# A change to a kernel

A Trainium2 kernel in raw Bass. Each change is traced through the code before it is run; then its result is given, and at the end why.

## The inputs

From the reference program:

~~~python
kernel_name = 'mk_seq_postln_d1_jaxref_r8_549e9b'
_drawn_inputs = setup_inputs
def setup_inputs(seed: int=0):
    np.random.seed(seed)
    _w = jnp.asarray
    def _L0_attn_setup():
        import jax, jax.numpy as jnp
        import numpy as np
        HEAD_NUM = 16
        NEG_BIG = 1000000.0
        key = jax.random.key(seed)
        ks = jax.random.split(key, 5)
        E = 128
        B, S = (1, 512)
        x = jax.random.normal(ks[0], (B, S, E), dtype=jnp.float32)
        W1 = jax.random.normal(ks[1], (E, 3 * E), dtype=jnp.float32) * (1.0 / np.sqrt(E))
        b1 = jax.random.normal(ks[2], (3 * E,), dtype=jnp.float32) * 0.02
        Wp = jax.random.normal(ks[3], (E, E), dtype=jnp.float32) * (1.0 / np.sqrt(E))
        bp = jax.random.normal(ks[4], (E,), dtype=jnp.float32) * 0.02
        return {'x': x, 'W1': W1, 'b1': b1, 'Wp': Wp, 'bp': bp}
    _L0_attn_in = _L0_attn_setup()
    def _L0_ffn_setup():
        import jax, jax.numpy as jnp
        import numpy as np
        DIM = 128
        def _reference_tuple_inner(x, W_r, W_k, W_v, mu_r, mu_k):
            B, T, C = x.shape
            x_prev = jnp.concatenate([jnp.zeros((B, 1, C), x.dtype), x[:, :-1, :]], axis=1)
            xr = mu_r * x + (1.0 - mu_r) * x_prev
            xk = mu_k * x + (1.0 - mu_k) * x_prev
            r = jax.nn.sigmoid(jnp.einsum('btc,dc->btd', xr, W_r))
            k = jnp.einsum('btc,dc->btd', xk, W_k)
            k_act = jnp.square(jax.nn.relu(k))
            out = r * jnp.einsum('btc,dc->btd', k_act, W_v)
            new_state = x[:, -1, :]
            return (out, new_state)
        key = jax.random.key(seed)
        ks = jax.random.split(key, 6)
        B, T, C = (8, 256, DIM)
        x = jax.random.normal(ks[0], (B, T, C), dtype=jnp.float32)
        s = 1.0 / np.sqrt(C)
        W_r = jax.random.uniform(ks[1], (C, C), jnp.float32, -s, s)
        W_k = jax.random.uniform(ks[2], (C, C), jnp.float32, -s, s)
        W_v = jax.random.uniform(ks[3], (C, C), jnp.float32, -s, s)
        mu_r = jax.random.uniform(ks[4], (C,), jnp.float32)
        mu_k = jax.random.uniform(ks[5], (C,), jnp.float32)
        return {'x': x, 'W_r': W_r, 'W_k': W_k, 'W_v': W_v, 'mu_r': mu_r, 'mu_k': mu_k}
    _L0_ffn_in = _L0_ffn_setup()
    _d = {'L0_attn_x': _L0_attn_in['x'], 'L0_attn_W1': _L0_attn_in['W1'], 'L0_attn_b1': _L0_attn_in['b1'], 'L0_attn_Wp': _L0_attn_in['Wp'], 'L0_attn_bp': _L0_attn_in['bp'], 'L0_ffn_W_r': _L0_ffn_in['W_r'], 'L0_ffn_W_k': _L0_ffn_in['W_k'], 'L0_ffn_W_v': _L0_ffn_in['W_v'], 'L0_ffn_mu_r': _L0_ffn_in['mu_r'], 'L0_ffn_mu_k': _L0_ffn_in['mu_k']}
    _x0 = _d['L0_attn_x']
    _d['L0_attn_x'] = jax.random.normal(jax.random.fold_in(jax.random.key(seed), 1), (16, 512, 128), dtype=_x0.dtype)
    del _x0
    return _d
def setup_inputs(seed=0):
    import zlib
    import numpy as np
    out = dict(_drawn_inputs(seed))
    spreads = {}
    factors = {'L0_attn_b1': 3.065, 'L0_attn_bp': 2.784, 'L0_ffn_W_r': 3.182, 'L0_ffn_mu_r': 6.298}
    for name, (base, spread) in spreads.items():
        noise = np.random.default_rng([zlib.crc32(name.encode()), seed]).standard_normal(out[name].shape)
        drawn = base * np.exp(spread * noise) if base else spread * noise
        out[name] = jnp.asarray(drawn.astype(out[name].dtype))
    for name, factor in factors.items():
        out[name] = (out[name] * factor).astype(out[name].dtype)
    return out
~~~

## The kernel

This version passes the check below. Parts that the changes do not touch are left out, as marked.

~~~python
from contextlib import ExitStack
import concourse.bass as bass
from concourse import mybir
F32 = mybir.dt.float32
BF16 = mybir.dt.bfloat16
ACT = mybir.ActivationFunctionType
ALU = mybir.AluOpType
AX_X = mybir.AxisListType.X
P = 128
BATCH, SEQ, E = 16, 512, 128
HEADS, DH = 16, 8
PAIRS = HEADS // 2
BLK = 128
SQUARE = 32
SQUARES = SEQ // SQUARE
# ... lines 16 to 18 left out
TT = SEQ // P
CHUNKS = 5
GROUPS = 2 * CHUNKS
BANKS = 3
QUARTET = 4
# ... lines 24 to 47 left out
def bank(n):
    return n % BANKS
def bank_free(n):
    return n - BANKS + 1
def active(stage, b):
    return 0 <= b + OFFSET[stage] < BATCH
def before(stage, b):
    return min(max(b + OFFSET[stage], 0), BATCH)
# ... lines 56 to 62 left out
    return 1 if (use, n) in EARLY_OPS else 0
# ... lines 64 to 82 left out
        for _, use, n in uses:
# ... lines 84 to 88 left out
def exp_chunk(c, i):
    if c == CHUNKS - 1:
        return [(i - i % 2 + j, i % 2, 2, SEQ // 2 * j, SEQ // 2) for j in range(2)]
    head = (c // 2 + i) % 2
    if c % 2 == 0:
        return [(i, head, 0, 0, SEQ)]
    return [(i, head, 1, 0, SEQ - BLK), (i, head, 3, SEQ - BLK, BLK)]
# ... lines 96 to 102 left out
def block_program(nc, x, xT_in, W1, columns, Wp, bp, Wff, consts, out):
    with ExitStack() as ctx:
# ... lines 105 to 108 left out
        def sem(name):
            return ctx.enter_context(nc.semaphore(name))
# ... lines 111 to 115 left out
        wffT = sb("wffT", [E, 3, E])
        value_weights = sb("value_weights", [E, E])
# ... lines 118 to 122 left out
        mus = scalars[:, 3:5]
# ... lines 124 to 130 left out
        vop = sb("vop", [P, 2, TT, PAIRS, 2, 4 * DH])
# ... lines 132 to 134 left out
        probs = sb("probs", [P, 2, QUARTET, SEQ])
        osum = sb("osum", [P, 2, SEQ])
        turned = sb("turned", [P, SQUARES, 2, 2, DH])
        inv = sb("inv", [P, 2, SQUARES, 2])
        attn = sb("attn", [P, SQUARES, 2, 2, DH])
        attnT = sb("attnT", [E, SEQ])
# ... lines 141 to 143 left out
        stats = sb("stats", [P, 2, TT, 6])
        moments = sb("moments", [P, 2, TT, 2])
        vareps = sb("vareps", [P, 2, TT])
        rstd = sb("rstd", [P, 2, TT])
        shift = sb("shift", [P, TT])
        h = sb("h", [P, 2, TT, E])
        hT = sb("hT", [P, SEQ + 1])
        step_d = sb("step_d", [P, SEQ])
        scaled = sb("scaled", [P, SEQ])
        mixed = sb("mixed", [P, 2, SEQ])
        krelu = sb("krelu", [P, SEQ])
        ksq = sb("ksq", [P, SEQ])
        gate = sb("gate", [P, SEQ])
        gated = sb("gated", [P, SEQ])
        z = sb("z", [P, TT, E])
        result = sb("result", [P, TT, E])
# ... lines 160 to 166 left out
        tps = ps("tps", [P, BANKS, SEQ])
        sps = ps("sps", [P, BANKS, SEQ])
        ops = ps("ops", [P, SEQ])
# ... lines 170 to 194 left out
        s_reduced = sem("s_reduced")
        max_turned = sem("max_turned")
        max_high = sem("max_high")
        max_split = sem("max_split")
        max_out = sem("max_out")
        max_in = [sem("max_in0"), sem("max_in1")]
# ... lines 201 to 206 stand in the diff
        inv_done = sem("inv_done")
        attn_done = sem("attn_done")
        attnT_done = sem("attnT_done")
        xbias_done = sem("xbias_done")
        stats_done = sem("stats_done")
# ... lines 212 to 215 left out
        step_done = sem("step_done")
        scaled_done = sem("scaled_done")
        mixed_done = sem("mixed_done")
        ksq_done = sem("ksq_done")
        z_done = sem("z_done")
        stats2_done = sem("stats2_done")
        moments2_done = sem("moments2_done")
        vareps2_done = sem("vareps2_done")
        rstd2_done = sem("rstd2_done")
        product2_done = sem("product2_done")
        shift2_done = sem("shift2_done")
# ... lines 227 to 233 stand in the diff
        gate_written = sem("gate_written")
        gate_copied = sem("gate_copied")
        value_written = sem("value_written")
        gated_done = sem("gated_done")
        def wait(eng, semaphore, value):
            if value > 0:
                eng.wait_ge(semaphore, value)
        def is_written(eng, use, n, taken=None):
            if 0 <= n < BATCH and spare_bank(use, n) != taken:
                eng.wait_ge(spare_written[spare_bank(use, n)], COUNTS[use, n] + 1)
        def is_read(eng, use, n, taken=None):
            if 0 <= n < BATCH and spare_bank(use, n) != taken:
                eng.wait_ge(spare_read[spare_bank(use, n)], COUNTS[use, n] + 1)
# ... lines 247 to 249 left out
        def max_bank(n):
            if n >= 4 * GROUPS:
                return sps[:, bank(n), :]
            side = (4 * GROUPS - 1 - n) // BANKS % 2
            return (sps, tps)[side][:, bank(n), :]
        def run_steps(step):
            for b in range(FIRST_STEP, LAST_STEP + 1):
                step(b)
        block = ctx.enter_context(nc.Block())
        LAST = BATCH - 1
        HALF = SEQ // 2
        first_banks = [spare, sps[:, 1]]
        gate_banks = [tps[:, 0], tps[:, 1]]
        value_banks = [tps[:, 2], sps[:, 2]]
        def tiles_of(half):
            return range(2 * half, 2 * half + 2)
        def load_operand(queue, par, half, qk_i, hh):
            prs = slice(QUARTET * half, QUARTET * half + QUARTET)
            r = HROWS * hh
            queue.dma_start((qop, kop)[qk_i][r:r + TERMS, par, prs, :],
                            d_parts[par, qk_i, hh, prs].rearrange("p d s n -> (d s) p n")).then_inc(ops_in[half], 16)
        def parts_apart(w):
# ... lines 272 to 274 left out
        def _(sp):
# ... lines 276 to 279 left out
            sp.dma_start(wffT[:], Wff).then_inc(weights_in, 16)
# ... lines 281 to 295 left out
            def step(b):
                par, other = b % 2, 1 - b % 2
                if active("D", b):
                    wait(sp, xbias_done, before("D", b))
                    sp.dma_start(xres[:], x[b + OFFSET["D"]].rearrange("(t p) e -> p t e", p=P)).then_inc(xres_in, 16)
                if active("S", b):
                    wait(sp, parts_out, 48 * before("S", b))
                    wait(sp, t_done, 4 * GROUPS * before("T", b))
                    wait(sp, s_done, 4 * GROUPS * before("S", b))
# ... lines 305 to 324 left out
                elif active("A", b):
# ... lines 326 to 333 left out
                    if active("T", b):
                        wait(sp, t_done, 4 * GROUPS * before("T", b) + 4 * CHUNKS)
                    if active("S", b):
                        wait(sp, s_done, 4 * GROUPS * before("S", b) + 2 * GROUPS)
# ... lines 338 to 342 left out
                if active("F", b) and before("F", b) < LAST:
                    wait(sp, result_done, before("F", b) + 1)
                    sp.dma_start(out[b + OFFSET["F"]].rearrange("(t p) e -> p t e", p=P), result[:]).then_inc(stored, 16)
            run_steps(step)
            for half in range(2):
                sp.wait_ge(finish["result"], half + 1)
                sp.dma_start(out[LAST].rearrange("(t p) e -> p t e", p=P)[:, 2 * half:2 * half + 2],
                             last_result[:, 2 * half:2 * half + 2, :]).then_inc(stored, 16)
            sp.wait_ge(stored, 16 * (BATCH + 1))
        @block.tensor
        def _(pe):
# ... lines 354 to 360 left out
            def tokens_by_weights(spare, tokensT, weights):
                for t in range(TT):
                    last = nc.tensor.matmul(spare[:, P * t:P * t + P], tokensT[:, P * t:P * t + P], weights,
                                            start=True, stop=True)
                return last
# ... lines 366 to 370 left out
            def spare_use(use, n):
                k, par = spare_bank(use, n), n % 2
# ... lines 373 to 381 left out
                elif use == "project":
                    wait(pe, attnT_done, n + 1)
# ... lines 384 to 390 left out
                elif use == "key":
                    wait(pe, mixed_done, 2 * n + 1)
                    last = nc.tensor.matmul(spare[:], wffT[:, 1, :], mixed[:, 1, :], start=True, stop=True)
                elif use == "gate":
                    wait(pe, mixed_done, 2 * n + 2)
                    last = tokens_by_weights(spare, mixed[:, 0, :], wffT[:, 0, :])
                elif use == "value":
                    wait(pe, ksq_done, n + 1)
                    last = tokens_by_weights(spare, ksq, value_weights[:])
                last.then_inc(spare_written[k], 1)
            def t_chunks(batch, g, i):
                n, par = 4 * GROUPS * batch + 4 * g + i, batch % 2
# ... lines 403 to 408 left out
                wait(pe, exp_done, bank_free(n + 1))
                if n == 0:
                    wait(pe, s_reduced, 4 * GROUPS - BANKS)
                chunks = [exp_chunk(c, i), exp_chunk(c, i + 1)]
                for j in range(len(chunks[0])):
                    for k in range(2):
                        t, hh, a, off, w = chunks[k][j]
# ... lines 416 to 422 left out
            def s_masks(batch, g, i):
                n = 4 * GROUPS * batch + 4 * g + i
                half, c = divmod(g, CHUNKS)
                wait(pe, s_reduced, n + 1 - 2 * BANKS + 1 if batch == 0 else bank_free(n + 1))
# ... lines 427 to 440 left out
            def s_chunks(batch, g, i):
                n, par = 4 * GROUPS * batch + 4 * g + i, batch % 2
# ... lines 443 to 446 left out
                for j, (a, off, w) in enumerate(blocks):
                    for k in range(2):
                        pair = QUARTET * half + i + k
                        for hh in range(2):
                            r = slice(HROWS * hh, HROWS * hh + TERMS)
                            out = HROWS * half_of(i + k, hh)
                            last = nc.tensor.matmul(max_bank(n + k)[out:out + QBLK, off:off + w],
                                                    qop[r, par, pair, QBLK * a:QBLK * a + QBLK],
                                                    kop[r, par, pair, 0:w], start=False,
# ... lines 456 to 461 stand in the diff
                if c == 0:
                    wait(pe, o_copied, 2 * batch + half)
                    if half == 0:
                        is_read(pe, "v1", batch)
                        if batch == 0:
                            for use, n in EARLY_OPS:
                                is_read(pe, use, n)
                wait(pe, masked, GROUPS * batch + g + 1)
# ... lines 470 to 472 left out
                for k in range(per_pair):
                    for t in range(QUARTET):
                        _, hh, j, i = by_pair[per_pair * t + k]
                        _, _, a, off, w = exp_chunk(c, i)[j]
# ... lines 477 to 480 left out
                last.then_inc(pv_done, 1)
            def step(b):
                if b == 1 - OFFSET["A"]:
                    setup_rest()
                for g in range(GROUPS):
                    tb, tg = late(b, g)
                    for i in range(0, QUARTET, 2):
                        if active("T", tb):
                            t_chunks(before("T", tb), tg, i)
                        if active("S", b):
                            s_masks(before("S", b), g, i)
                            s_chunks(before("S", b), g, i)
                        for _, use, n in ORDER[b, g, i // 2]:
# ... lines 494 to 521 stand in the diff
                                 mixed[:, 1, HALF * half:HALF * half + HALF], start=True, stop=True)\
                    .then_inc(finish["key"], 1)
            def finish_gate(half):
                pe.wait_ge(finish["mix_r"], half + 1)
                by_weights(gate_banks[half], half, mixed[:, 0, :], wffT[:, 0, :]).then_inc(finish["gate"], 1)
            def finish_value(half):
                pe.wait_ge(finish["ksq"], half + 1)
                if half == 1:
                    pe.wait_ge(gate_copied, 1)
                by_weights(value_banks[half], half, ksq, value_weights[:]).then_inc(finish["value"], 1)
# ... lines 532 to 538 left out
        def _(act):
# ... lines 540 to 542 left out
            for hh in range(2):
                r = HROWS * hh + TERMS
                act.dma_start(kop[r:r + MROWS].rearrange("r a p n -> r (a p) n"),
                              one_rows[:].unsqueeze(1).to_broadcast([MROWS, 2 * PAIRS, SEQ])).then_inc(kop_ones, 16)
            act.wait_ge(biases_in, 16)
            def setup_rest():
                act.wait_ge(weights_in, 16 * 3)
                nc.scalar.activation(value_weights[:], wffT[:, 2, :], ACT.Copy, scale=0.5).then_inc(setup_act, 1)
                act.wait_ge(setup_pe, 1)
                nc.scalar.copy(bias_row[:], tps[:, 1, 0:E]).then_inc(setup_act, 1)
            def spare_use(use, n):
                if use in ("project", "value"):
                    return
                k, par = spare_bank(use, n), n % 2
                spare = spares[k]
                is_written(act, use, n)
                if use in ("v0", "v1"):
# ... lines 560 to 562 left out
                    wait(act, pv_done, GROUPS * (n - 1))
# ... lines 564 to 574 left out
                elif use == "hT":
                    wait(act, mixed_done, 2 * n)
                    ins = nc.scalar.copy(hT[:, 1:SEQ + 1], spare[:])
                elif use == "key":
                    wait(act, ksq_done, n)
# ... lines 580 to 584 left out
            def exp_chunk_of(batch, g, i):
                half, c = divmod(g, CHUNKS)
                if i == 0:
                    wait(act, pv_done, GROUPS * batch + g - 1)
                n = 4 * GROUPS * batch + 4 * g + i
                wait(act, t_done, n + 1)
                nc.scalar.activation(probs[:, g % 2, i, :], tps[:, bank(n), :], ACT.Exp, scale=SCALE)\
                    .then_inc(exp_done, 1)
            def copy_o(n, half):
                wait(act, turned_done, 2 * n + half - 1)
                wait(act, pv_done, GROUPS * n + CHUNKS * (half + 1))
                nc.scalar.copy(osum[:, half, :], ops[:]).then_inc(o_copied, 1)
            def split_middle(n, i):
                is_read(act, "qk"[i], n)
                nc.scalar.copy(part(i, 1), qk_rest[:, i, :]).then_inc(qk_middle, 1)
            def normalise(n, half):
                wait(act, shift2_done, n + 1)
                wait(act, stored, 16 * n)
                for t in tiles_of(half):
                    last = nc.scalar.activation(result[:, t, :], z[:, t, :], ACT.Identity, bias=shift[:, t:t + 1],
                                                scale=rstd[:, 1, t:t + 1])
                if half == 1:
                    last.then_inc(result_done, 1)
            def step(b):
                if b == 1 - OFFSET["A"]:
                    act.wait_ge(first_out[1], 48)
                    load_operand(act, b % 2 ^ 1, 0, 1, 1)
                    setup_rest()
                for g in range(GROUPS):
                    tb, tg = late(b, g)
                    for place in range(2):
# ... lines 616 to 622 stand in the diff
                        for _, use, n in ORDER[b, g, place]:
                            spare_use(use, n)
                        if place == 0 and tg in (4, 5) and active("F", tb) and before("F", tb) < LAST - 2:
                            normalise(before("F", tb), tg - 4)
                    if g in (2, 3) and active("A", b) and before("A", b) > 0:
                        split_middle(before("A", b), g - 2)
# ... lines 629 to 642 stand in the diff
                nc.scalar.copy(hT[:, 1 + HALF * half:1 + HALF * half + HALF], first_banks[half][:, 0:HALF])\
                    .then_inc(finish["hT_copied"], 1)
            act.wait_ge(ksq_done, LAST)
            for half in range(2):
                cols = slice(HALF * half, HALF * half + HALF)
                act.wait_ge(finish["key"], half + 1)
                nc.scalar.activation(krelu[:, cols], first_banks[half][:, 0:HALF], ACT.Relu).then_inc(finish["relu"], 1)
# ... lines 650 to 655 stand in the diff
            nc.vector.memset(ones[:], 1.0)
            nc.vector.memset(hT[:, 0:1], 0.0)
            nc.vector.memset(half_power[:], -0.5).then_inc(armed, 1)
            dve.wait_ge(consts_in, 16)
            nc.vector.tensor_copy(dup[:], cst[:, C_DUP:C_DUP + P])
# ... lines 661 to 664 left out
            def reduce_chunk(batch, g, i):
                n, par = 4 * GROUPS * batch + 4 * g + i, batch % 2
# ... lines 667 to 671 left out
                last.then_inc(s_reduced, 1)
# ... lines 673 to 680 left out
            def spare_use(use, n):
# ... lines 682 to 691 left out
                elif use == "project":
                    wait(dve, xbias_done, n + 1)
# ... lines 694 to 696 left out
                elif use == "value":
                    wait(dve, z_done, n)
# ... lines 699 to 702 left out
            def turn_maxima(n, half):
                wait(dve, s_reduced, 4 * GROUPS * n + 2 * GROUPS * (half + 1))
# ... lines 705 to 707 left out
            def turn_sums(n, half):
                m = 2 * n + half
                wait(dve, o_copied, m + 1)
                wait(dve, attn_done, m)
                nc.vector.transpose(turned[:].rearrange("q b s h d -> q (b s h d)"), osum[:, half, :])\
                    .then_inc(turned_done, 1)
                wait(dve, turned_done, m + 1)
                nc.vector.reciprocal(inv[:, half], turned[:, :, 1, :, 0]).then_inc(inv_done, 1)
            def divide(n, half):
                m = 2 * n + half
                wait(dve, inv_done, m + 1)
                wait(dve, attnT_done, n)
                nc.vector.tensor_tensor(attn[:, :, half], turned[:, :, 0],
                                        inv[:, half].unsqueeze(3).to_broadcast([P, SQUARES, 2, DH]), ALU.mult)\
                    .then_inc(attn_done, 1)
            def turn_back(n):
                wait(dve, attn_done, 2 * n + 2)
                is_written(dve, "project", n - 1)
                nc.vector.transpose(attnT[:], attn[:].rearrange("q b s h d -> q (b s h d)")).then_inc(attnT_done, 1)
            def normalise(i, n, half, src, dst, done_rstd, done):
                wait(dve, done_rstd, n + 1)
                for t in tiles_of(half):
                    last = nc.vector.tensor_scalar(dst[:, t, :], src[:, t, :], moments[:, i, t, 0:1],
                                                   rstd[:, i, t:t + 1], ALU.subtract, ALU.mult)
                if half == 1:
                    last.then_inc(done, 1)
            def step(b):
                for g in range(GROUPS):
                    tb, tg = late(b, g)
                    if active("S", b):
                        reduce_chunk(before("S", b), g, 0)
                        reduce_chunk(before("S", b), g, 1)
                    if g == CHUNKS and active("S", b):
                        turn_maxima(before("S", b), 0)
                    if g == 0 and active("S", b - 1):
# ... lines 743 to 751 stand in the diff
                        turn_sums(before("T", tb), 0)
                    if tg == CHUNKS + 3 and active("T", tb):
                        divide(before("T", tb), 0)
                    if tg == 6 and active("D", tb) and before("D", tb) < LAST:
                        normalise(0, before("D", tb), 1, y, h[:, before("D", tb) % 2], rstd_done, h_done)
# ... lines 757 to 765 left out
                    if tg == 9 and active("E", tb) and before("E", tb) < LAST - 1:
                        n = before("E", tb)
                        wait(dve, z_done, n + 1)
                        layer_norm_moments(z, 1, n, stats2_done, moments2_done)
                    if tg == 5 and active("D", tb) and before("D", tb) < LAST:
                        n = before("D", tb)
# ... lines 772 to 777 stand in the diff
                last.then_inc(made, 1)
                dve.wait_ge(made, half + 1)
                for t in tiles_of(half):
                    last = nc.vector.bn_aggr(out=moments[:, t, :], in_=stats[:, t, :])
                last.then_inc(to, 1)
            def finish_normalise(half, src, dst, moments, rstd, ready, to):
                dve.wait_ge(ready, half + 1)
                for t in tiles_of(half):
# ... lines 786 to 793 stand in the diff
                                        xbias[:, ts].rearrange("p t e -> p (t e)"), ALU.add)\
# ... lines 795 to 815 stand in the diff
                nc.vector.tensor_tensor(ksq[:, cols], krelu[:, cols], krelu[:, cols], ALU.mult)\
                    .then_inc(finish["ksq"], 1)
            def finish_gated(half):
                ts, cols = slice(2 * half, 2 * half + 2), slice(HALF * half, HALF * half + HALF)
                dve.wait_ge(finish["gate_copied"], half + 1)
                dve.wait_ge(finish["value"], half + 1)
                nc.vector.scalar_tensor_tensor(last_gated[:, cols], last_gate[:, cols], 1.0,
                                               value_banks[half][:, 0:HALF], ALU.add, ALU.mult)\
                    .then_inc(finish["gated"], 1)
                dve.wait_ge(finish["gated"], half + 1)
                nc.vector.tensor_tensor(last_z[:, ts].rearrange("p t e -> p (t e)"), last_gated[:, cols],
                                        h[:, LAST % 2, ts].rearrange("p t e -> p (t e)"), ALU.add)\
# ... lines 828 to 842 stand in the diff
        def _(pool):
            nc.gpsimd.memset(vop[:], 0.0).then_inc(vop_cleared, 1)
            pool.wait_ge(vop_cleared, 1)
            for hh in range(2):
                last = nc.gpsimd.memset(vop[:].rearrange("k b t p h c -> k (b t p) h c")[
                    :, :, hh, (2 + hh) * DH:(3 + hh) * DH], 1.0)
            last.then_inc(vop_cleared, 1)
            pool.wait_ge(armed, 1)
            def mask_group(batch, g):
                wait(pool, exp_done, 4 * GROUPS * batch + 4 * g + 4)
                for _, _, _, off, _ in exp_chunk(g % CHUNKS, 0):
                    v = probs[:, g % 2, :, off:off + BLK]
# ... lines 855 to 860 stand in the diff
            def split_max(n, half):
                m = 2 * n + half
                wait(pool, max_turned, m + 1)
                wait(pool, max_out, 64 * m)
                nc.gpsimd.tensor_scalar(max_parts[:, 0, :], maxT[:], 1.0, 0.0, ALU.mult, ALU.add).then_inc(max_high, 1)
                wait(pool, max_high, m + 1)
                nc.gpsimd.tensor_tensor(max_parts[:, 1, :], maxT[:], max_parts[:, 0, :], ALU.subtract)\
                    .then_inc(max_split, 1)
            def shift_of(n):
                wait(pool, rstd2_done, n + 1)
                nc.gpsimd.tensor_tensor(shift[:], moments[:, 1, :, 0], rstd[:, 1, :], ALU.mult).then_inc(product2_done, 1)
                wait(pool, product2_done, n + 1)
                nc.gpsimd.tensor_scalar(shift[:], shift[:], -1.0, None, ALU.mult).then_inc(shift2_done, 1)
            def inverse_deviation(i, n, done_moments, done_eps, done_rstd):
                wait(pool, done_moments, n + 1)
                nc.gpsimd.tensor_scalar(vareps[:, i, :], moments[:, i, :, 1], EPS, None, ALU.add).then_inc(done_eps, 1)
                wait(pool, done_eps, n + 1)
                nc.gpsimd.tensor_tensor(rstd[:, i, :], vareps[:, i, :], half_power[:], ALU.pow).then_inc(done_rstd, 1)
            def mix_step(n):
                is_read(pool, "hT", n)
                nc.gpsimd.tensor_tensor(step_d[:], hT[:, 1:SEQ + 1], hT[:, 0:SEQ], ALU.subtract)\
                    .then_inc(step_done, 1)
            def residual(n):
                if n == 0:
                    pool.wait_ge(setup_act, 2)
                wait(pool, xres_in, 16 * (n + 1))
                is_read(pool, "project", n - 1)
                nc.gpsimd.tensor_tensor(xbias[:], xres[:], bias_row[:].unsqueeze(1).to_broadcast([P, TT, E]),
                                        ALU.add).then_inc(xbias_done, 1)
            def mix_scale(n, i):
                wait(pool, step_done if i == 1 else mixed_done, n + 1 if i == 1 else 2 * n + 1)
                nc.gpsimd.tensor_scalar(scaled[:], step_d[:], mus[:, i:i + 1], None, ALU.mult).then_inc(scaled_done, 1)
            def mix_add(n, i):
                wait(pool, scaled_done, 2 * n + 2 - i)
                nc.gpsimd.tensor_tensor(mixed[:, i, :], scaled[:], hT[:, 0:SEQ], ALU.add).then_inc(mixed_done, 1)
# ... lines 896 to 904 stand in the diff
                        inverse_deviation(1, before("F", tb), moments2_done, vareps2_done, rstd2_done)
                        shift_of(before("F", tb))
                    if g == 4 and active("A", b):
                        split_low(before("A", b), 1)
                    if tg == 2 and active("D", tb) and before("D", tb) < LAST:
                        residual(before("D", tb))
                    if tg == 3 and active("E", tb) and before("E", tb) < LAST - 1:
                        n = before("E", tb)
                        is_read(pool, "key", n)
                        nc.gpsimd.tensor_tensor(ksq[:], krelu[:], krelu[:], ALU.mult).then_inc(ksq_done, 1)
                    if tg == 5 and active("D", tb) and before("D", tb) < LAST:
                        inverse_deviation(0, before("D", tb), moments_done, vareps_done, rstd_done)
                    if tg == 6 and active("E", tb) and before("E", tb) < LAST - 1:
                        n = before("E", tb)
                        is_read(pool, "value", n)
# ... lines 920 to 932 stand in the diff
                    if g == CHUNKS and active("S", b):
                        split_max(before("S", b), 0)
# ... lines 935 to 946 stand in the diff
                nc.gpsimd.tensor_scalar(vareps[:, 0, ts], moments[:, ts, 1], EPS, None, ALU.add).then_inc(vareps_done, 1)
                pool.wait_ge(vareps_done, made)
                nc.gpsimd.tensor_tensor(rstd[:, ts], vareps[:, 0, ts], half_power[:, ts], ALU.pow).then_inc(to, 1)
            for half in range(2):
                finish_deviation(half, moments[:, 0], rstd[:, 0], finish["moments"], finish["rstd"], LAST + half + 1)
            pool.wait_ge(gated_done, 1)
            pool.wait_ge(result_done, LAST - 1)
# ... lines 954 to 959 stand in the diff
def shape_constants(np):
    c = np.zeros((P, C_END), np.float32)
    c[:, C_IDENT:C_IDENT + P] = np.eye(P)
    c[:, C_DUP:C_DUP + P] = np.tile(np.eye(QBLK), (2, 2))
    c[:, C_MASK:C_MASK + QBLK] = np.tile(np.triu(np.full((QBLK, QBLK), MASKED), 1), (2, 1))
# ... lines 965 to 998 left out
~~~

## The check

Each version is built for the chip and then run in the instruction-level simulator with its race detector on. The run must end, and the outputs must be finite and agree with the reference within bounds. A version can fail by a data race, a semaphore race, a deadlock, NaN or inf, wrong values, a read of memory that it has not written, or a refusal by the build. The simulator fills memory that was never written with NaN and refuses most reads of bytes that still belong to an earlier tile.

## Change 1, to the kernel above

~~~diff
--- before.py
+++ after.py
@@ -201,6 +201,7 @@
         t_done = sem("t_done")
         exp_done = sem("exp_done")
         masked = sem("masked")
+        last_masked = sem("last_masked")
         pv_done = sem("pv_done")
         o_copied = sem("o_copied")
         turned_done = sem("turned_done")
@@ -227,7 +228,7 @@
         result_done = sem("result_done")
         stored = sem("stored")
         finish = {name: sem("finish_" + name) for name in (
-            "project", "y", "stats", "moments", "rstd", "h", "hT", "hT_copied", "step", "mix_k", "mix_r", "key", "relu",
+            "copied", "turned", "inv", "attn", "attnT", "project", "y", "stats", "moments", "rstd", "h", "hT", "hT_copied", "step", "mix_k", "mix_r", "key", "relu",
             "ksq", "gate", "gate_copied", "value", "gated", "z", "stats2", "moments2", "rstd2", "result")}
         key_written = sem("key_written")
         key_copied = sem("key_copied")
@@ -456,6 +457,23 @@
                                                     stop=j == len(blocks) - 1, skip_group_check=True)
                         if j == len(blocks) - 1:
                             last.then_inc(s_done, 1)
+            def pv_last():
+                par, c = LAST % 2, CHUNKS - 1
+                for side in range(2):
+                    pe.wait_ge(last_masked, side + 1)
+                    for hh in range(2):
+                        for t in tiles_of(side):
+                            i, j = 2 * side + hh, t - 2 * side
+                            _, _, a, off, w = exp_chunk(c, i)[j]
+                            last = nc.tensor.matmul(ops[32 * t:32 * t + 32, BLK * a:SEQ],
+                                                    vop[:, par, a, QUARTET + t, hh, :],
+                                                    probs[:, (GROUPS - 1) % 2, i, off:off + w],
+                                                    start=False, stop=True, skip_group_check=True)
+                last.then_inc(pv_done, 1)
+            def other_key():
+                pe.wait_ge(s_reduced, 4 * GROUPS * BATCH)
+                wait(pe, mixed_done, 2 * LAST - 1)
+                nc.tensor.matmul(sps[:, 0], wffT[:, 1, :], mixed[:, 1, :], start=True, stop=True).then_inc(key_written, 1)
             def pv(batch, g):
                 par = batch % 2
                 half, c = divmod(g, CHUNKS)
@@ -494,28 +512,30 @@
                             spare_use(use, n)
                         if i == 0 and tg in OUTPUTS_FIRST and active("T", tb):
                             pv(before("T", tb), tg - 1)
-                    if tg == 0 and active("D", tb):
+                    if tg == GROUPS - 1 and active("T", tb) and before("T", tb) == LAST:
+                        other_key()
+                    if tg == 0 and active("D", tb) and before("D", tb) == LAST:
+                        pv_last()
+                    elif tg == 0 and active("D", tb):
                         pv(before("D", tb), GROUPS - 1)
                     elif tg > 0 and tg not in OUTPUTS_FIRST and active("T", tb):
                         pv(before("T", tb), tg - 1)
             run_steps(step)
-            pe.wait_ge(s_reduced, 4 * GROUPS * BATCH)
+            wait(pe, ksq_done, LAST)
+            tokens_by_weights(sps[:, 0], ksq, value_weights[:]).then_inc(value_written, 1)
             is_read(pe, "hT", LAST - 1)
             is_read(pe, "v1", LAST)
-            wait(pe, attnT_done, LAST + 1)
             for half in range(2):
+                pe.wait_ge(finish["attnT"], half + 1)
                 by_weights(first_banks[half], half, attnT, wp[:]).then_inc(finish["project"], 1)
-            wait(pe, mixed_done, 2 * LAST - 1)
-            nc.tensor.matmul(sps[:, 0], wffT[:, 1, :], mixed[:, 1, :], start=True, stop=True).then_inc(key_written, 1)
-            wait(pe, mixed_done, 2 * LAST)
-            tokens_by_weights(sps[:, 2], mixed[:, 0, :], wffT[:, 0, :]).then_inc(gate_written, 1)
+                if half == 0:
+                    wait(pe, mixed_done, 2 * LAST)
+                    tokens_by_weights(sps[:, 2], mixed[:, 0, :], wffT[:, 0, :]).then_inc(gate_written, 1)
             for half in range(2):
                 pe.wait_ge(finish["h"], half + 1)
                 for i, t in enumerate(tiles_of(half)):
                     last = nc.tensor.transpose(first_banks[half][:, P * i:P * i + P], h[:, LAST % 2, t, :], ident)
                 last.then_inc(finish["hT"], 1)
-            wait(pe, ksq_done, LAST)
-            tokens_by_weights(sps[:, 0], ksq, value_weights[:]).then_inc(value_written, 1)
             def finish_key(half):
                 pe.wait_ge(finish["mix_k"], half + 1)
                 nc.tensor.matmul(first_banks[half][:, 0:HALF], wffT[:, 1, :],
@@ -616,7 +636,7 @@
                         if active("T", tb):
                             exp_chunk_of(before("T", tb), tg, 2 * place)
                             exp_chunk_of(before("T", tb), tg, 2 * place + 1)
-                        if place == 0 and tg == 1 and active("D", tb):
+                        if place == 0 and tg == 1 and active("D", tb) and before("D", tb) < LAST:
                             copy_o(before("D", tb), 1)
                         if place == 0 and tg == CHUNKS + 1 and active("T", tb):
                             copy_o(before("T", tb), 0)
@@ -629,14 +649,21 @@
                     if g in (0, 1) and active("A", b) and before("A", b) == 0:
                         split_middle(0, g)
             run_steps(step)
+            def copy_tokens(half):
+                cols = slice(HALF * half, HALF * half + HALF)
+                wait(act, turned_done, 2 * LAST)
+                act.wait_ge(pv_done, GROUPS * BATCH - 1 + half)
+                nc.scalar.copy(osum[:, 1, cols], ops[:, cols]).then_inc(finish["copied"], 1)
             act.wait_ge(key_written, 1)
             act.wait_ge(ksq_done, LAST - 1)
             nc.scalar.activation(krelu[:], sps[:, 0], ACT.Relu).then_inc(key_copied, 1)
+            copy_tokens(0)
+            normalise(LAST - 2, 0)
+            copy_tokens(1)
+            normalise(LAST - 2, 1)
             act.wait_ge(gate_written, 1)
             is_read(act, "value", LAST - 2)
             nc.scalar.activation(gate[:], sps[:, 2], ACT.Tanh, scale=0.5).then_inc(gate_copied, 1)
-            for half in range(2):
-                normalise(LAST - 2, half)
             act.wait_ge(mixed_done, 2 * LAST)
             for half in range(2):
                 act.wait_ge(finish["hT"], half + 1)
@@ -650,6 +677,8 @@
                 act.wait_ge(finish["gate"], half + 1)
                 nc.scalar.activation(last_gate[:, cols], gate_banks[half][:, 0:HALF], ACT.Tanh, scale=0.5)\
                     .then_inc(finish["gate_copied"], 1)
+            for half in range(2):
+                normalise(LAST - 1, half)
         @block.vector
         def _(dve):
             nc.vector.memset(one_rows[:], -1.0).then_inc(ones_ready, 1)
@@ -743,9 +772,9 @@
                         turn_maxima(before("S", b - 1), 1)
                     for _, use, n in ORDER[b, g, 0]:
                         spare_use(use, n)
-                    if tg == 2 and active("D", tb):
+                    if tg == 2 and active("D", tb) and before("D", tb) < LAST:
                         turn_sums(before("D", tb), 1)
-                    if tg == 3 and active("D", tb):
+                    if tg == 3 and active("D", tb) and before("D", tb) < LAST:
                         divide(before("D", tb), 1)
                         turn_back(before("D", tb))
                     if tg == CHUNKS + 2 and active("T", tb):
@@ -772,6 +801,31 @@
                         wait(dve, z_done, n - 1)
                         normalise(0, n, 0, y, h[:, n % 2], rstd_done, h_done)
             run_steps(step)
+            def mix_other():
+                is_read(dve, "hT", LAST - 1)
+                wait(dve, mixed_done, 2 * (LAST - 1))
+                nc.vector.tensor_tensor(step_d[:], hT[:, 1:SEQ + 1], hT[:, 0:SEQ], ALU.subtract).then_inc(step_done, 1)
+                wait(dve, step_done, LAST)
+                for i in (1, 0):
+                    nc.vector.scalar_tensor_tensor(mixed[:, i, :], step_d[:], mus[:, i:i + 1], hT[:, 0:SEQ],
+                                                   ALU.mult, ALU.add).then_inc(mixed_done, 1)
+            def turn_tokens(half):
+                squares = slice(SQUARES // 2 * half, SQUARES // 2 * half + SQUARES // 2)
+                cols = slice(HALF * half, HALF * half + HALF)
+                dve.wait_ge(finish["copied"], half + 1)
+                wait(dve, attn_done, 2 * LAST + 1)
+                nc.vector.transpose(turned[:, squares].rearrange("q b s h d -> q (b s h d)"), osum[:, 1, cols])\
+                    .then_inc(finish["turned"], 1)
+                dve.wait_ge(finish["turned"], half + 1)
+                nc.vector.reciprocal(inv[:, 1, squares], turned[:, squares, 1, :, 0]).then_inc(finish["inv"], 1)
+                dve.wait_ge(finish["inv"], half + 1)
+                nc.vector.tensor_tensor(attn[:, squares, 1], turned[:, squares, 0],
+                                        inv[:, 1, squares].unsqueeze(3).to_broadcast([P, SQUARES // 2, 2, DH]), ALU.mult)\
+                    .then_inc(finish["attn"], 1)
+                dve.wait_ge(finish["attn"], half + 1)
+                is_written(dve, "project", LAST - 1)
+                nc.vector.transpose(attnT[:, cols], attn[:, squares].rearrange("q b s h d -> q (b s h d)"))\
+                    .then_inc(finish["attnT"], 1)
             def finish_moments(half, src, stats, moments, made, to):
                 for t in tiles_of(half):
                     last = nc.vector.bn_stats(out=stats[:, t, :], in_=src[:, t, :])
@@ -786,8 +840,7 @@
                     last = nc.vector.tensor_scalar(dst[:, t, :], src[:, t, :], moments[:, t, 0:1], rstd[:, t:t + 1],
                                                    ALU.subtract, ALU.mult)
                 last.then_inc(to, 1)
-            dve.wait_ge(xbias_done, BATCH)
-            for half in range(2):
+            def finish_y(half):
                 ts = slice(2 * half, 2 * half + 2)
                 dve.wait_ge(finish["project"], half + 1)
                 nc.vector.tensor_tensor(y[:, ts].rearrange("p t e -> p (t e)"), first_banks[half][:, 0:HALF],
@@ -795,21 +848,16 @@
                     .then_inc(finish["y"], 1)
                 dve.wait_ge(finish["y"], half + 1)
                 finish_moments(half, y, stats[:, 0], moments[:, 0], finish["stats"], finish["moments"])
-            for half in range(2):
-                finish_normalise(half, y, h[:, LAST % 2], moments[:, 0], rstd[:, 0], finish["rstd"], finish["h"])
-            for half in range(2):
+            def finish_step(half):
                 cols = slice(HALF * half, HALF * half + HALF)
                 dve.wait_ge(finish["hT_copied"], half + 1)
                 nc.vector.tensor_tensor(step_d[:, cols], hT[:, 1 + HALF * half:1 + HALF * half + HALF], hT[:, cols],
                                         ALU.subtract).then_inc(finish["step"], 1)
                 dve.wait_ge(finish["step"], half + 1)
-                for i, name in ((1, "mix_k"), (0, "mix_r")):
-                    nc.vector.scalar_tensor_tensor(mixed[:, i, cols], step_d[:, cols], mus[:, i:i + 1], hT[:, cols],
-                                                   ALU.mult, ALU.add).then_inc(finish[name], 1)
-            dve.wait_ge(z_done, LAST - 1)
-            dve.wait_ge(gate_copied, 1)
-            dve.wait_ge(value_written, 1)
-            nc.vector.scalar_tensor_tensor(gated[:], gate[:], 1.0, sps[:, 0], ALU.add, ALU.mult).then_inc(gated_done, 1)
+            def finish_mix(half, i):
+                cols = slice(HALF * half, HALF * half + HALF)
+                nc.vector.scalar_tensor_tensor(mixed[:, i, cols], step_d[:, cols], mus[:, i:i + 1], hT[:, cols],
+                                               ALU.mult, ALU.add).then_inc(finish[("mix_r", "mix_k")[i]], 1)
             def finish_square(half):
                 cols = slice(HALF * half, HALF * half + HALF)
                 dve.wait_ge(finish["relu"], half + 1)
@@ -828,15 +876,30 @@
                     .then_inc(finish["z"], 1)
                 dve.wait_ge(finish["z"], half + 1)
                 finish_moments(half, last_z, last_stats, last_moments, finish["stats2"], finish["moments2"])
+            mix_other()
+            turn_tokens(0)
+            turn_tokens(1)
+            dve.wait_ge(xbias_done, BATCH)
+            finish_y(0)
+            finish_y(1)
+            finish_normalise(0, y, h[:, LAST % 2], moments[:, 0], rstd[:, 0], finish["rstd"], finish["h"])
+            dve.wait_ge(z_done, LAST - 1)
+            dve.wait_ge(gate_copied, 1)
+            dve.wait_ge(value_written, 1)
+            nc.vector.scalar_tensor_tensor(gated[:], gate[:], 1.0, sps[:, 0], ALU.add, ALU.mult).then_inc(gated_done, 1)
+            finish_normalise(1, y, h[:, LAST % 2], moments[:, 0], rstd[:, 0], finish["rstd"], finish["h"])
+            finish_step(0)
+            finish_mix(0, 1)
+            finish_mix(0, 0)
+            finish_step(1)
+            finish_mix(1, 1)
             finish_square(0)
+            finish_mix(1, 0)
             finish_square(1)
             dve.wait_ge(z_done, LAST)
             layer_norm_moments(z, 1, LAST - 1, stats2_done, moments2_done)
             finish_gated(0)
             finish_gated(1)
-            dve.wait_ge(stored, 16 * (LAST - 1))
-            for half in range(2):
-                normalise(1, LAST - 1, half, z, result, rstd2_done, result_done)
             for half in range(2):
                 finish_normalise(half, last_z, last_result, last_moments, last_rstd, finish["rstd2"], finish["result"])
         @block.gpsimd
@@ -855,6 +918,15 @@
                     last = nc.gpsimd.affine_select(out=v, in_=v, compare_op=ALU.is_ge, fill=0.0, base=0,
                                                    pattern=[[0, QUARTET], [1, BLK]], channel_multiplier=-1)
                 last.then_inc(masked, 1)
+            def mask_last():
+                g = GROUPS - 1
+                for side in range(2):
+                    wait(pool, exp_done, 4 * GROUPS * BATCH - 2 + 2 * side)
+                    for _, _, _, off, _ in exp_chunk(CHUNKS - 1, 0):
+                        v = probs[:, g % 2, 2 * side:2 * side + 2, off:off + BLK]
+                        last = nc.gpsimd.affine_select(out=v, in_=v, compare_op=ALU.is_ge, fill=0.0, base=0,
+                                                       pattern=[[0, 2], [1, BLK]], channel_multiplier=-1)
+                    last.then_inc(last_masked, 1)
             def split_low(n, i):
                 wait(pool, qk_middle, 2 * n + i + 1)
                 nc.gpsimd.tensor_tensor(part(i, 2), qk_rest[:, i, :], part(i, 1), ALU.subtract).then_inc(qk_split, 1)
@@ -896,9 +968,10 @@
             def step(b):
                 for g in range(GROUPS):
                     tb, tg = late(b, g)
-                    last_masks = active("T", tb) and before("T", tb) == LAST and tg >= GROUPS - 2
-                    if last_masks:
-                        mask_group(LAST, tg)
+                    last_batch = active("T", tb) and before("T", tb) == LAST
+                    if last_batch and tg == GROUPS - 2:
+                        inverse_deviation(1, LAST - 2, moments2_done, vareps2_done, rstd2_done)
+                        shift_of(LAST - 2)
                     if tg == 0 and active("E", tb) and before("E", tb) < LAST - 1:
                         mix_add(before("E", tb), 0)
                     if tg == 1 and active("F", tb) and before("F", tb) < LAST - 2:
@@ -920,13 +993,15 @@
                         wait(pool, result_done, n)
                         nc.gpsimd.tensor_tensor(z[:].rearrange("p t e -> p (t e)"), gated[:],
                                                 h[:, n % 2].rearrange("p t e -> p (t e)"), ALU.add).then_inc(z_done, 1)
-                    if tg == 8 and active("D", tb) and before("D", tb) < LAST:
+                    if tg == 8 and active("D", tb) and before("D", tb) < LAST - 1:
                         mix_step(before("D", tb))
                         mix_scale(before("D", tb), 1)
-                    if tg == 9 and active("D", tb) and before("D", tb) < LAST:
+                    if tg == 9 and active("D", tb) and before("D", tb) < LAST - 1:
                         mix_add(before("D", tb), 1)
                         mix_scale(before("D", tb), 0)
-                    if active("T", tb) and not last_masks:
+                    if last_batch and tg == GROUPS - 1:
+                        mask_last()
+                    elif active("T", tb):
                         mask_group(before("T", tb), tg)
                     if g == 3 and active("A", b):
                         split_low(before("A", b), 0)
@@ -935,12 +1010,9 @@
                     if g == 0 and active("S", b - 1):
                         split_max(before("S", b - 1), 1)
             run_steps(step)
-            residual(LAST)
-            mix_add(LAST - 1, 0)
             pool.wait_ge(key_copied, 1)
             nc.gpsimd.tensor_tensor(ksq[:], krelu[:], krelu[:], ALU.mult).then_inc(ksq_done, 1)
-            inverse_deviation(1, LAST - 2, moments2_done, vareps2_done, rstd2_done)
-            shift_of(LAST - 2)
+            residual(LAST)
             def finish_deviation(half, moments, rstd, ready, to, made):
                 ts = slice(2 * half, 2 * half + 2)
                 pool.wait_ge(ready, half + 1)
@@ -954,6 +1026,7 @@
             nc.gpsimd.tensor_tensor(z[:].rearrange("p t e -> p (t e)"), gated[:],
                                     h[:, (LAST - 1) % 2].rearrange("p t e -> p (t e)"), ALU.add).then_inc(z_done, 1)
             inverse_deviation(1, LAST - 1, moments2_done, vareps2_done, rstd2_done)
+            shift_of(LAST - 1)
             for half in range(2):
                 finish_deviation(half, last_moments, last_rstd, finish["moments2"], finish["rstd2"],
                                  LAST + half + 3)
~~~

### Trace

1. Hunks in order.
- New semaphore `last_masked`; new `finish` names `copied`, `turned`, `inv`, `attn`, `attnT`.
- PE: `pv_last` (writes `ops`, reads `vop`, `probs`; `last_masked`, `pv_done`) and `other_key` (writes `sps[:, 0]`; `s_reduced`, `mixed_done`, `key_written`).
- PE step: `other_key()` at `tg == 9` of the last T batch; `pv_last()` replaces `pv(LAST, 9)`.
- PE tail: value matmul first; project waits on `finish["attnT"]` per half; gate sits between the halves.
- ACT step: `copy_o(LAST, 1)` removed.
- ACT tail: `copy_tokens` (`ops` to `osum[:, 1]`; `pv_done`, `finish["copied"]`), interleaved with `normalise(LAST - 2, ·)`; `normalise(LAST - 1, ·)` added at the end.
- DVE step: `turn_sums`, `divide`, `turn_back` of LAST removed.
- DVE tail: `mix_other` (`step_d`, `mixed`), `turn_tokens` (`turned`, `inv`, `attn`, `attnT`), tail reordered, DVE normalise of LAST-1 removed.
- Pool: `mask_last`; deviation and shift of LAST-2 moved into the loop; mixing of LAST-1 removed; `residual(LAST)` after `ksq`; `shift_of(LAST - 1)` added.

2. Constants: `LAST = 15`, `GROUPS = 10`, `BATCH = 16`, `HALF = 256`, `BLK = 128`. `exp_done`, `t_done` and `s_reduced` end at 640.

3. Masks. `mask_last` waits `exp_done >= 638` for side 0 and 640 for side 1. The last group has n = 636..639, each raising `exp_done` to n+1. So 638 covers i = 0, 1 and 640 covers i = 2, 3, the slots `probs[:, 1, 2*side:2*side+2]`. Offsets from `exp_chunk(4, 0)` are 0 and 256. The view is [P, 2, 128] and the pattern `[[0, 2], [1, BLK]]` matches it. `last_masked` reaches 1, then 2, and `pv_last` waits `side + 1`. `masked` stops at 159, and `pv(15, 8)` needs 150 + 8 + 1 = 159, which is met.

4. Indices of `pv_last`. Side 0, hh 0, t 0: i = 0, j = 0, `exp_chunk(4, 0)[0]` = (0, 0, 2, 0, 256). Side 1, hh 1, t 3: i = 3, j = 1, entry (3, 1, 2, 256, 256). Pair and head agree with t and hh. In every entry a = 2, so the output is `ops[32t:32t+32, 256:512]`, 256 wide, equal to w. Columns 0:256 of `ops` are finished after group 8 and `pv_last` leaves them alone.

5. Count of `pv_done`. `pv` ends in one `last.then_inc(pv_done, 1)` per group, and `copy_o` confirms the count with `GROUPS * n + CHUNKS * (half + 1)`. After `pv(15, 8)` the value is 159. `pv_last` has one increment, after all eight matmuls, giving 160. `copy_tokens` waits `GROUPS * BATCH - 1 + half`: 159 for half 0 and 160 for half 1.

6. Can `copy_tokens(0)` run while `pv_last` writes? `ops = ps("ops", [P, SEQ])` has 512 columns, which in fp32 (the only non-transpose matmul output on trn2) is 2 KiB, one bank. `copy_tokens(0)` reads `ops[:, 0:256]` on all 128 partitions. `pv_last` writes `ops[32t:32t+32, 256:512]` for t = 0..3, all four quadrants of that bank. The bytes are disjoint. The Trainium skill, "PSUM — Partial Sum Buffer", states that two engines on one bank and quadrant collide even at disjoint columns, and that the guard must go by bank and quadrant.

7. What orders the two? The waits ahead of the copy on ACT are `key_written >= 1`, `ksq_done >= 14`, `turned_done >= 30` and `pv_done >= 159`.
- `key_written` comes from `other_key`, called at `tg == 9` before `pv(15, 8)`.
- `pv_done >= 159` comes from `pv(15, 8)`, directly after. `pv_last` follows at the next `tg == 0`.
- `turned_done >= 30` is `turn_sums(14, 1)` and `ksq_done >= 14` is batch 13's square, both earlier.
None of them implies the end of `pv_last`. In the other direction `pv_last` waits only on `last_masked`, which derives from `exp_done`, raised on ACT before the copy is issued; no wait on `finish["copied"]` appears on PE. One unchanged piece could add an order: a wait in ACT's remaining loop groups on a PE increment issued after `pv_last`. `ORDER` is left out, so that is not shown. The printed guards empty those groups: `copy_o` and `normalise` are excluded there, and the distinct value 159 is useful only if the copy runs ahead of the increment to 160. On the printed lines, the ScalarE read and the TensorE writes of the `ops` bank are unordered.

8. `copy_tokens(1)` waits for 160, so it follows `pv_last`. Its write to `osum[:, 1]` follows the last reader `turn_sums(14, 1)` through `turned_done >= 30`.

9. `other_key` writes `sps[:, 0]` after `s_reduced >= 640`, so the score banks are drained. It also waits `mixed_done >= 29`. Pool now mixes batches 0..13, giving 28. `mix_other` waits 28, then raises 29 with `mixed[:, 1]` and 30 with `mixed[:, 0]`, the same order as before. `step_done` goes 14 to 15 and `wait(dve, step_done, LAST)` fits. A cycle is possible if the DVE loop needs PE work issued after `other_key`. The printed uses of such work (`turn_sums(15, 1)`, `divide`, `turn_back`) are removed, and `turn_sums(15, 0)` needs `pv_done >= 155` only. The placement of `hT` of batch 14 lies in the left-out `ORDER`.

10. `sps[:, 0]` reuse. ACT's Relu reads it and raises `key_copied`; Pool waits on that, squares, and raises `ksq_done` to 15; the value matmul waits 15. DVE reads the value after `value_written`. That chain is closed. The gate matmul writes `sps[:, 2]` after `mixed_done >= 30`, and `finish_value(1)` still waits `gate_copied`.

11. `turn_tokens`. Eight squares × 32 values give 256 columns. Each instruction waits on its predecessor's `finish` count. `attn_done >= 31` is `divide(15, 0)`, the last reader of `turned`, and that divide waited `attnT_done >= 15`, so `attn` is free. `attnT` is overwritten after `is_written(dve, "project", 14)`.

12. `shift` and `result`. The moved `shift_of(13)` raises `shift2_done` to 14, as `normalise(13, ·)` needs. `shift_of(14)` comes after `pool.wait_ge(result_done, LAST - 1)`, which `normalise(13, 1)` raises to 14, so `shift`, `rstd[:, 1]` and `z` are free. `normalise(14, ·)` waits `shift2_done >= 15` and `stored >= 224`, then raises `result_done` to 15 for the store.

13. DVE tail. `finish_step` ends with its wait on `finish["step"]`, covering both mixes. The overwrite of `mixed` follows `hT_copied`, which follows PE transposes issued after the gate matmul; matmuls complete in program order according to the Trainium skill, "TensorE: Matmul & The Clock Gate". The `gated` instruction needs `gate_copied`, which depends on `finish["attnT"] >= 1` and `normalise(13, ·)`, neither later on DVE.

14. Weighing. Counts, shapes and the tail chains close. The open item is step 7: `copy_tokens(0)` reads the `ops` bank under `pv_done >= 159` while `pv_last` writes other columns of the same bank and quadrants, with no order either way. The missing order holds on every schedule, so it ranks above the possible cycle of step 9, which depends on omitted lines. The remaining doubt is a hidden order through `ORDER`. The forecast is a data race in the form of a PSUM bank conflict on `ops`.

Verdict before the run: it fails with a data race (chance of passing: 17 in 100).

### Result

The version failed with a data race.

~~~text
PsumBankConflict: PSUM bank conflict (core 0): Activation READ(ops) and the earlier PE WRITE(ops) both use PSUM bank 6, partitions 0-31, and nothing orders them: the earlier instruction is PE instruction #5076 and engine Activation is only synchronized with PE instructions through #5073.
Prior Instruction I-7021 :  PE Matmult out=[dt.float32@ops_set+256:[[512, 32], [1, 256]]] in=[dt.float32@probs_set+2560:[[4096, 128], [1, 256]], dt.float32@vop_set+3360:[[4096, 128], [1, 32]]] start_tensor_calc=False stop_tensor_calc=True tile_size=(128, 32) tile_position=(0, 0) 
Current Instruction I-9084 : ACT TensorCopy wait:S[pv_done]>=159 out=[dt.float32@osum_set+512:[[1024, 128], [1, 256]]] in=[dt.float32@ops_set:[[512, 128], [1, 256]]]  update:S[finish_copied]++1
~~~

## Trying a fix

Steps 6 and 7 found this. Activation I-9084 is `copy_tokens(0)`, released at 159; PE #5076 (I-7021) is `pv_last` writing `ops` column 256 onwards, beyond #5073, in bank 6, partitions 0-31. The copy must await 160; holding PE for it risks a cycle.

~~~diff
--- before.py
+++ after.py
@@ -653,5 +653,5 @@
                 cols = slice(HALF * half, HALF * half + HALF)
                 wait(act, turned_done, 2 * LAST)
-                act.wait_ge(pv_done, GROUPS * BATCH - 1 + half)
+                act.wait_ge(pv_done, GROUPS * BATCH)
                 nc.scalar.copy(osum[:, 1, cols], ops[:, cols]).then_inc(finish["copied"], 1)
             act.wait_ge(key_written, 1)
~~~

`pv_last` raises `pv_done` to 160 after its eighth matmul, so both copies now follow every TensorE write of the `ops` bank. `copy_tokens(1)` already needed 160, and `pv_last` depends on masks and exponentials, not on either copy, so no cycle is added. The split into halves stays. What remains is a second fault hidden behind this one, most likely in the early overwrite of `mixed` by `mix_other`, whose order rests on the left-out `ORDER`. Chance of passing: 77 in 100.

The patched version passed the check.

The run confirms the added order: with both copies at `pv_done` 160 no conflict, cycle or wrong value showed; the patched version was not run on a chip. The patch cures the fault and gives up the overlap of `copy_tokens(0)` with `pv_last`. "The copy must await 160" is too strong: a wait on `finish["copied"]` ahead of `pv_last` would order the two as well. The cycle feared there, like the hazard on `mixed`, was a guess at the left-out `ORDER`; no second fault showed.

## Why change 1 failed

The rule comes from the Trainium skill, "PSUM — Partial Sum Buffer": two engines on one bank and quadrant collide even at disjoint columns, so the guard has to go by bank and quadrant. Before the change `copy_o(LAST, 1)` waited `GROUPS * n + CHUNKS * (half + 1)`, which is the final count and came after every write of `ops`.

On a chip, an overlap would raise `PSUM_COLLISION` and give the reader wrong data according to that page; not run.

The trace in hindsight. Steps 5 to 7 decided it. Step 7's order of `other_key` before `pv(15, 8)` rests on the left-out `OUTPUTS_FIRST`; either order comes before `pv_last`. Step 7's "The printed guards empty those groups" goes too far: `spare_use` still runs there for whatever the left-out `ORDER` places. Its doubt about a hidden order through `ORDER` is settled by the message, which puts the write beyond the last PE instruction that ACT is synchronized with. The one-bank size of `ops` in step 6 was inferred from the dtype rule; the message shows float32, 512 per row, in one bank. Step 9's possible cycle rested on left-out lines; the patched version keeps `other_key` and `mix_other` unchanged and ended, so it has no such cycle in simulation.

To carry over. When a PSUM evacuation is split by columns so that part starts early, check that no matmul can still be writing any column of the same bank and quadrant: the early copy must be ordered after those writes, or the late writes must go to another bank or quadrant or be held until the early copy is done.
